# Transformer with MoE, softmax and linear attention, and fp4 feed-forward blocks

A Trainium2 kernel in Tile, and a series of changes to it. Each change is traced through the code, then its result is given.

The residual stream stays in SBUF as the eight tiles `xb`, and each phase normalises rows of it, runs its matmuls and adds the result back. In `fp4_phase` the 32 row tiles are handled as 16 pairs over 18 loop trips: later pairs are fetched and normalised while pair p is multiplied and pairs p - 1 and p - 2 are rounded, turned and projected down. PE builds the gate, up and down products in PSUM, the last of these in the one-slot `acc` bank. ScalarE does the table functions and copies out of PSUM, VectorE the rounding and residual adds, and Pool some multiplies and the indirect fetches of `back`. Those four engines keep the written order in this phase, and the framework adds semaphores for data dependences and for reuse of tile slots.

## The inputs

The reference program's inputs, by name, type and shape:

~~~text
L0_attn_x: float32 [4, 1024, 256]
L0_attn_W_qkv: float32 [768, 256]
L0_attn_W_o: float32 [256, 256]
L0_ffn_W_router: float32 [256, 4]
L0_ffn_W1: float32 [4, 256, 1024]
L0_ffn_b1: float32 [4, 1024]
L0_ffn_Wo: float32 [1024, 256]
L0_ffn_bo: float32 [256]
L0_ffn_ln_gamma: float32 [256]
L0_ffn_ln_beta: float32 [256]
L1_attn_Wqkv: float32 [256, 768]
L1_attn_bqkv: float32 [768]
L1_attn_gamma_q: float32 [256]
L1_attn_beta_q: float32 [256]
L1_attn_gamma_k: float32 [256]
L1_attn_beta_k: float32 [256]
L1_attn_Wo: float32 [256, 256]
L1_attn_bo: float32 [256]
L1_ffn_w_gate: float32 [704, 256]
L1_ffn_w_up: float32 [704, 256]
L1_ffn_w_down: float32 [256, 704]
~~~

## The kernel

This version passes the check below. Parts that the changes do not touch are left out, as marked.

~~~python
import itertools
import math
from contextlib import ExitStack
from types import SimpleNamespace
import numpy as np
import concourse.bass as bass
import concourse.tile as tile
from concourse import mybir
from concourse.masks import make_causal_mask, make_identity
from concourse._compat import with_exitstack
F32 = mybir.dt.float32
BF16 = mybir.dt.bfloat16
U32 = mybir.dt.uint32
I32 = mybir.dt.int32
AF = mybir.ActivationFunctionType
ALU = mybir.AluOpType
AX = mybir.AxisListType
P = 128
NB, T, D = 4, 1024, 256
NT = NB * T
BLK = 512
TPB = BLK // P
NBLK = NT // BLK
KD = D // P
H = 16
HD = D // H
NG = 4
E, FF = 4, 1024
NF = FF // P
TT = NT // P
EB = 256
NE = NT // EB + E - 1
NE2 = NE * EB // P
FI = 704
FIH = FI // 2
NFI = 6
QB = 16
WHOLES = 1.5 * 2.0**23
NEG = -1.0e30
# ... lines 40 to 64 left out
):
    nc = tc.nc
    const = ctx.enter_context(tc.tile_pool(name="const", bufs=1))
    xpool = ctx.enter_context(tc.tile_pool(name="xres", bufs=1))
    small = ctx.enter_context(tc.tile_pool(name="small", bufs=4))
    psum = {}
    def divide_psum(name, singles):
        if psum:
            psum["open"].close()
        psum["open"] = ExitStack()
        psum["pool"] = psum["open"].enter_context(
            tc.tile_pool(name=name, bufs=1, space=bass.MemoryType.PSUM, reuse_waits="tile")
        )
        psum["singles"] = singles
    ctx.callback(lambda: psum["open"].close())
    divide_psum("psum0", 3)
    def pair(which):
        return psum["pool"].tile([P, 2, 512], F32, tag=f"pair{which}", name=f"pair{which}")
    def bank(shape):
        return psum["pool"].tile(shape, F32, tag="bank", name="bank", bufs=psum["singles"])
    def acc_bank(shape):
        return psum["pool"].tile(shape, F32, tag="acc", name="acc", bufs=1)
    def keep_awake(n, after=None):
        idle = bank([P, BLK])
        for _ in range(n):
            if after is None:
                w, t = ones16, ones16.unsqueeze(1).to_broadcast([P, TPB, P])
            else:
                w, t = after, ident.unsqueeze(1).to_broadcast([P, 2, P])
            size = t.shape[1]
            to = idle.rearrange("p (i c) -> p i c", c=P)[:, 0:size]
            tc.keep_in_program_order(nc.tensor.matmul(to, lhsT=w, rhs=t, start=True, stop=True))
    xb = []
    for b in range(NBLK):
        t = xpool.tile([P, TPB, D], F32, tag=f"x{b}", name=f"x{b}")
        xb.append(t)
    def load_x(b):
        nc.sync.dma_start(out=xb[b], in_=x[b * BLK : (b + 1) * BLK, :].rearrange("(i p) d -> p i d", p=P))
    def load(ap, name, eng, pool=const):
        t = pool.tile(list(ap.shape), F32, tag=name, name=name)
        eng.dma_start(out=t, in_=ap)
        return t
    def load_row(ap, name, eng, pool=const):
        t = pool.tile([P, ap.shape[1]], F32, tag=name, name=name)
        eng.dma_start(out=t, in_=ap.broadcast_to([P, ap.shape[1]]))
        return t
    load_x(0)
    wr0 = load(f0_wr, "wr", nc.scalar)
    b1 = const.tile([E * NF, P], F32, tag="b1", name="b1")
# ... lines 114 to 120 left out
    eps5 = const.tile([P, 1], F32, tag="eps5", name="eps5")
    nc.gpsimd.memset(eps5, 1e-5)
    ident = const.tile([P, P], F32, tag="ident", name="ident")
    make_identity(nc, ident)
    ones16 = const.tile([P, P], BF16, tag="ones16", name="ones16")
    nc.gpsimd.memset(ones16, 1.0)
    mask_q = const.tile([P, BLK], BF16, tag="mask_q", name="mask_q")
    keep_kq = const.tile([P, P], F32, tag="keep_kq", name="keep_kq")
    own = const.tile([P, 2, 8, HD + 1], F32, tag="own", name="own")
    parity = const.tile([P, 2], F32, tag="parity", name="parity")
    row1of2 = const.tile([P, 1], F32, tag="row1of2", name="row1of2")
    before16 = const.tile([P, P], BF16, tag="before16", name="before16")
# ... lines 133 to 136 left out
    def counting(name, shape, base, pattern, cm):
        whole = const.tile([P] + shape, U32, tag=name + "u", name=name + "u")
        nc.gpsimd.iota(whole, pattern=pattern, base=base, channel_multiplier=cm)
        t = const.tile([P] + shape, F32, tag=name, name=name)
        nc.vector.tensor_copy(t, whole)
        return t
    along = const.tile([P, P], BF16, tag="along", name="along")
    nc.gpsimd.iota(along, pattern=[[1, P]], base=0, channel_multiplier=0, allow_small_or_imprecise_dtypes=True)
    token = const.tile([P, TT, 2], BF16, tag="token", name="token")
# ... lines 146 to 156 left out
    apart = const.tile([P, E], F32, tag="apart", name="apart")
    apart16 = const.tile([1, TPB, E], BF16, tag="apart16", name="apart16")
# ... lines 159 to 161 left out
    rank = const.tile([P, E], F32, tag="rank", name="rank")
    for e in range(E):
        nc.gpsimd.memset(rank[:, e : e + 1], float(E - e))
    zero1 = const.tile([P, 1], F32, tag="zero1", name="zero1")
    nc.gpsimd.memset(zero1, 0.0)
    dram = ctx.enter_context(tc.tile_pool(name="dram", bufs=1, space=bass.MemoryType.DRAM))
    attn = ExitStack()
    apool = attn.enter_context(tc.tile_pool(name="attn", bufs=1, reuse_waits="tile"))
    vas = [apool.tile([P, T // P, H, 32], F32, tag=f"va{i}", name=f"va{i}") for i in range(2)]
    low = [apool.tile([P, TPB, NG, 32], F32, tag=f"low{i}", name=f"low{i}") for i in range(2)]
# ... lines 172 to 197 left out
    def over_tiles(row):
        return row.unsqueeze(1).to_broadcast([P, TPB, D])
    def inverse_roots(dst, src, eps):
        n = src.shape[1]
        v = small.tile([P, TPB], F32, tag="root_v", name="root_v")[:, 0:n]
        u = small.tile([P, TPB], F32, tag="root_u", name="root_u")[:, 0:n]
        y = small.tile([P, TPB], F32, tag="root_y", name="root_y")[:, 0:n]
        nc.vector.tensor_scalar(v, src, eps, None, ALU.add)
        nc.vector.tensor_scalar(y.bitcast(I32), v.bitcast(I32), -0.5, float(0x5F3759DF), ALU.mult, ALU.add)
        for step in range(3):
            nc.vector.scalar_tensor_tensor(u, y, -0.5, y, ALU.mult, ALU.mult)
            nc.vector.tensor_tensor(u, u, v, ALU.mult)
            nc.vector.scalar_tensor_tensor(dst if step == 2 else y, u, 1.5, y, ALU.add, ALU.mult)
    def norm_block(dst, src, eps, last=None, roots=None):
        n = src.shape[1]
        mv = small.tile([P, TPB, 2], F32, tag="mv", name="mv")
        for i in range(n):
            st = small.tile([P, 6], F32, tag="st", name="st")
            nc.vector.bn_stats(st, src[:, i, :])
            nc.vector.bn_aggr(mv[:, i, :], st)
        rstd = small.tile([P, TPB], F32, tag="rstd", name="rstd")
        if roots is nc.vector:
            inverse_roots(rstd[:, 0:n], mv[:, 0:n, 1], eps)
        else:
            std = small.tile([P, TPB], F32, tag="std", name="std")
            nc.scalar.activation(std[:, 0:n], mv[:, 0:n, 1], AF.Sqrt, bias=eps)
            nc.vector.reciprocal(rstd[:, 0:n], std[:, 0:n])
        if last is nc.scalar:
            off = small.tile([P, TPB], F32, tag="off", name="off")
# ... lines 227 to 232 left out
        for i in range(n):
            nc.vector.tensor_scalar(
                dst[:, i, :], src[:, i, :], mv[:, i, 0:1], rstd[:, i : i + 1], ALU.subtract, ALU.mult
            )
    def transpose_block(dst, src):
        for k in range(KD):
            pt = bank([P, BLK])
            for i in range(TPB):
                nc.tensor.transpose(pt[:, bass.ts(i, P)], src[:, i, bass.ts(k, P)], ident)
            nc.scalar.copy(dst[:, k, :], pt)
    b1T = const.tile([P, E, NF], F32, tag="b1T", name="b1T")
# ... lines 244 to 247 left out
    def moe_phase(tag, between, router=None):
        y_d = dram.tile([NE * EB, D], F32, tag=f"y_d{tag}", name=f"y_d{tag}")
        y_at = const.tile([P, TT], U32, tag=f"y_at{tag}", name=f"y_at{tag}")
        with tc.tile_pool(name=f"moe{tag}", bufs=2, reuse_waits="tile") as wp, tc.tile_pool(
            name=f"sort{tag}", bufs=1
        ) as sp:
            if router is None:
                router = moe_router(
                    lambda: wp.tile([P, TPB, D], F32, tag="xn", name="xn"),
                    lambda: wp.tile([P, KD, BLK], F32, tag="xnT", name="xnT"),
                    lambda: wp.tile([P, TPB, 3, P], BF16, tag="marks", name="marks", bufs=1),
# ... lines 259 to 279 left out
        def fetch_back(pool, t0, n):
            back = pool.tile([P, n, D], F32, tag="back", name="back", bufs=4)
            for i in range(n):
                nc.gpsimd.indirect_dma_start(
                    back[:, i, :], None, y_d[:, :], bass.IndirectOffsetOnAxis(y_at[:, t0 + i : t0 + i + 1], 0)
                )
            return back
        def give_back(pool, b, pinned):
            for i in range(TPB):
                back = fetch_back(pool, b * TPB + i, 1)
                pinned(nc.vector.tensor_tensor(xb[b][:, i, :], xb[b][:, i, :], back[:, 0, :], ALU.add))
        give_back.fetch = fetch_back
        return give_back
    def moe_router(new_xn, new_xnT, new_marks):
        xn_d = dram.tile([NT, D], F32, tag="xn_d", name="xn_d", bufs=2)
        hot = const.tile([P, NBLK, TPB + 1, E], BF16, tag="hot", name="hot")
        nc.gpsimd.memset(hot[:, 0, TPB, :], 0.0)
        ranks = const.tile([P, TT], F32, tag="ranks", name="ranks")
        inv = const.tile([P, 2, P], F32, tag="inv", name="inv")
        held = {}
        def norm(b):
            xn = new_xn()
            norm_block(xn, xb[b], eps5, nc.scalar, nc.vector)
            nc.sync.dma_start(out=xn_d[b * BLK : (b + 1) * BLK, :].rearrange("(i p) d -> p i d", p=P), in_=xn)
            held["xn", b] = xn
        def turn(b):
            if ("xn", b) not in held:
                norm(b)
            held["xnT", b] = new_xnT()
            transpose_block(held["xnT", b], held.pop(("xn", b)))
        def choose(b):
# ... lines 311 to 317 left out
            top = small.tile([P, TPB], F32, tag="top", name="top")
            nc.vector.tensor_reduce(top, pl, AX.X, ALU.max)
            lg = small.tile([P, TPB, E], F32, tag="lg", name="lg")
# ... lines 321 to 330 left out
        def count(b):
# ... lines 332 to 345 left out
            lg = small.tile([P, TPB, E], F32, tag="lg", name="lg")
# ... lines 347 to 349 left out
            c = small.tile([P, TPB], F32, tag="c", name="c")
# ... lines 351 to 353 left out
            q = small.tile([P, TPB], F32, tag="q", name="q")
# ... lines 355 to 367 left out
        def invert(b):
            marks = held.pop(("marks", b))
            pv = bank([P, 2, P])
            for i in range(TPB):
                nc.tensor.matmul(
                    pv, lhsT=marks[:, i, 0, :], rhs=marks[:, i, 1:3, :], start=(i == 0), stop=(i == TPB - 1)
                )
            if b:
                nc.vector.tensor_tensor(inv, pv, inv, ALU.add)
            else:
                nc.vector.tensor_copy(inv, pv)
        def steps(b, ahead=None):
            def first():
                turn(b)
                if ahead is not None:
                    norm(ahead)
            def second():
                choose(b)
                if b:
                    invert(b - 1)
            return [first, second, lambda: count(b)]
# ... lines 389 to 391 left out
    def moe_plan(sp, hot, ranks, inv, y_at):
        def plan(name, shape, dtype=F32):
            return sp.tile([P] + shape, dtype, tag=name, name=name)
# ... lines 395 to 457 left out
    def moe_tile(wp, s, xn_d, y_d, wf0, w1_at, ids, b1s):
        w1 = wp.tile([P, KD * FF], F32, tag="w1", name="w1", bufs=3)
        nc.gpsimd.indirect_dma_start(w1, None, w1_rows, bass.IndirectOffsetOnAxis(w1_at[:, s : s + 1], 0))
        nj = EB // P
        xg = wp.tile([P, nj, D], F32, tag="xg", name="xg", bufs=4)
# ... lines 463 to 471 left out
        xgT = wp.tile([P, KD, EB], F32, tag="xgT", name="xgT")
# ... lines 473 to 476 left out
        for half in range(2):
            pg = pair("AB"[half]).rearrange("p a (c t) -> p (a c) t", t=EB)
            gt = wp.tile([P, NF // 2, EB], F32, tag="gT", name="gT", bufs=4)
# ... lines 480 to 491 left out
        y = wp.tile([P, nj, D], F32, tag="y", name="y")
# ... lines 493 to 509 left out
    def softmax_phase(give_back):
        with tc.tile_pool(name="sm1", bufs=1, reuse_waits="tile") as w1p, tc.tile_pool(
            name="sm2", bufs=2, reuse_waits="tile"
        ) as wp, tc.manual_schedule(engines={mybir.EngineType.PE}):
            held = {
                "q": [w1p.tile([P, T], F32, tag=f"qT{i}", name=f"qT{i}") for i in range(2)],
                "k": [w1p.tile([P, T], F32, tag=f"kT{i}", name=f"kT{i}") for i in range(3)],
# ... lines 517 to 523 left out
            idle = small.tile([P, 1], F32, tag="idle", name="idle")
# ... lines 525 to 535 left out
            def first(hb):
                for _ in range(KD):
                    yield next(values[hb])
                for step in softmax_project(wp, 0, held, hb):
                    yield step()
                softmax_spread(1, held)
                for _ in range(TPB):
                    yield next(values[hb])
# ... lines 544 to 559 left out
            for n in range(last + 1):
# ... lines 561 to 586 left out
                if n == last - 2:
                    router = moe_router(
                        lambda: wp.tile([P, TPB, D], F32, tag="xn", name="xn"),
                        lambda: w1p.tile([P, KD, BLK], F32, tag="xnT", name="xnT", bufs=2),
                        lambda: wp.tile([P, TPB, 3, P], BF16, tag="marks", name="marks", bufs=1),
# ... lines 592 to 609 left out
            out = softmax_out(b, (4, 5, 6, 7), held)
            for step in (out[0], choose, *out[1:], lambda: router.norm(7), count):
                step()
            keep_awake(10)
# ... lines 614 to 618 left out
    def softmax_fetch(wp, b, hb, held, give_back):
        held["back", b, hb] = [give_back.fetch(wp, (2 * b + hb) * TPB + i, 1) for i in range(TPB)]
    def softmax_inputs(wp, b, hb, held):
        xn = wp.tile([P, TPB, D], F32, tag="xn", name="xn")
        for i, back in enumerate(held.pop(("back", b, hb))):
            x1 = xb[2 * b + hb][:, i, :]
            add = nc.vector.tensor_tensor(x1, x1, back[:, 0, :], ALU.add)
            tc.keep_in_program_order(add)
        norm_block(xn, xb[2 * b + hb], eps5, None if b else nc.scalar)
        held["xn", b, hb] = xn
    def softmax_values(w1p, b, hb, held):
        held["xnT", b, hb] = xnT = w1p.tile([P, KD, BLK], F32, tag="xnT", name="xnT", bufs=2)
        va = vas[b % 2]
        xn = held.pop(("xn", b, hb))
        for k in range(KD):
            pt = bank([P, BLK])
# ... lines 635 to 653 left out
    def softmax_sums(wp, b, c, qb, held):
        few = small.tile([P, 8 * BLK // P], F32, tag="few", name="few")
        def spread(d):
            return d.rearrange("h (r c) -> (h r) c", c=8 * BLK // P)
        def fetch():
            nc.sync.dma_start(out=few, in_=spread(held["den", b, c, qb]))
        def invert():
            inv_d = dram.tile([8, BLK], F32, tag="inv_d", name="inv_d", bufs=3)
            tc.keep_in_program_order(nc.vector.reciprocal(few, few))
            nc.sync.dma_start(out=spread(inv_d), in_=few)
            held["rden", b, c, qb] = rden = wp.tile([P, BLK], F32, tag="den", name="den", bufs=3)
            for h in range(8):
                nc.sync.dma_start(out=rden[h * HD : (h + 1) * HD, :], in_=inv_d[h : h + 1, :].broadcast_to([HD, BLK]))
        def multiply():
            yT = held["yT", b, c, qb]
            tc.keep_in_program_order(nc.vector.tensor_tensor(yT, yT, held.pop(("rden", b, c, qb)), ALU.mult))
        return fetch, invert, multiply
    def softmax_quotients(b, c, qb, held):
        def divide(i):
            yT, den = held["yT", b, c, qb], held["den", b, c, qb]
            s = bass.ts(i, P)
            nc.vector.reciprocal(den[:, s], den[:, s])
            nc.vector.tensor_tensor(yT[:, s], yT[:, s], den[:, s], ALU.mult)
        return [lambda i=i: divide(i) for i in range(TPB)]
    def softmax_out(b, which, held):
        def project(i):
            qb = i // TPB
            po = bank([P, D])
            for k in range(KD):
                nc.tensor.matmul(
                    po,
                    lhsT=held["yT", b, k, qb][:, bass.ts(i % TPB, P)],
                    rhs=wo0[:, k, :],
# ... lines 687 to 689 left out
            res = xb[2 * b + qb][:, i % TPB, :]
            nc.vector.tensor_tensor(res, po, res, ALU.add)
        return [lambda i=i: project(i) for i in which]
    def softmax_project(wp, n, held, only=None):
        b, g = divmod(n, NG)
        def project(hb, which):
# ... lines 696 to 704 left out
            qk = wp.tile([P, BLK], F32, tag="qk", name="qk", bufs=4)
# ... lines 706 to 708 left out
        return [
            lambda hb=hb, which=which: project(hb, which)
            for hb in ((0, 1) if only is None else (only,))
            for which in (1, 0)
        ]
    def softmax_spread(n, held):
        for hb in range(2):
            for which, dst in ((1, held["k"][n % 3]), (0, held["q"][n % 2])):
                qk = held.pop(("qk", n, hb, which), None)
                if qk is None:
                    continue
                at = (n % 2) * 64
                nc.sync.dma_start(
                    out=dst.rearrange("(a two) c -> a two c", two=2)[:, 0, bass.ts(hb, BLK)],
                    in_=qk[at : at + 64, :],
                )
    def softmax_maxima(wp, n, qb, held):
        lo = low[qb]
        parts = {}
        def item(i, c):
            qT, kT = held["q"][n % 2], held["k"][n % 3]
            qt = qb * TPB + i
            cols = min(BLK, (qt + 1) * P - c * BLK)
            def scores(h):
                rows = bass.ts(h, 32)
                ps = bank([P, BLK])
                nc.tensor.matmul(
                    ps[:, 0:cols],
                    lhsT=qT[rows, bass.ts(qt, P)],
                    rhs=kT[rows, c * BLK : c * BLK + cols],
                    start=True,
                    stop=True,
                )
                return ps
            def least(h, ps):
                if c < qb:
                    if i not in parts:
                        parts[i] = small.tile([P, NG], F32, tag="part", name="part")
                    nc.vector.tensor_reduce(parts[i][:, h : h + 1], ps[:, 0:cols], AX.X, ALU.max, negate=True)
                    return
                seen = wp.tile([P, BLK], BF16, tag="seen", name="seen")
                nc.vector.tensor_tensor_reduce(
# ... lines 751 to 753 left out
                    scale=-1.0,
                    scalar=parts[i][:, h : h + 1] if qb else -NEG,
                    op0=ALU.add,
                    op1=ALU.min,
# ... lines 758 to 761 left out
    def softmax_quad(item):
        pss = [item.scores(h) for h in range(NG)]
        for h in range(NG):
            item.least(h, pss[h])
    def softmax_shift(wp, held, n, qb):
        pt = bank([P, BLK])
        for i in range(TPB):
            nc.tensor.transpose(pt[:, bass.ts(i, P)], low[qb][:, i].rearrange("p j c -> p (j c)"), ident)
        held["less", n, qb] = less = wp.tile([P, BLK], F32, tag="less", name="less", bufs=3)
        nc.vector.tensor_tensor(less, pt, held["q"][n % 2][:, bass.ts(qb, BLK)], ALU.add)
    def softmax_exponentials(wp, n, va, held, maxima, others, late, timed):
# ... lines 773 to 780 left out
        def products(qb, kt, c0, last, exs):
# ... lines 782 to 791 left out
            if kt == last:
                ys = wp.tile([P, BLK], F32, tag="ys", name="ys")
# ... lines 794 to 796 left out
                if g % 2 == 0:
                    held["yT", b, c, qb] = wp.tile([P, BLK], F32, tag="yT", name="yT", bufs=6)
                    held["den", b, c, qb] = (
                        dram.tile([8, BLK], F32, tag="den_d", name="den_d", bufs=3)
                        if detour
                        else wp.tile([P, BLK], F32, tag="den", name="den", bufs=3)
# ... lines 803 to 810 left out
        def some(s):
# ... lines 812 to 820 left out
            while others and credit[0] > 0.99:
                credit[0] -= 1
                others.pop(0)()
        before = None
        for s, (qb, kt, c0, last) in enumerate(steps):
            item = maxima.pop(0) if maxima else None
            exs = []
            pss = [bank([P, BLK]) for _ in range(NG)]
# ... lines 829 to 837 left out
            for a in range(2):
                ex = wp.tile([P, 2, BLK], F32, tag="ex", name="ex", bufs=4)
# ... lines 840 to 853 left out
            if item:
                softmax_quad(item)
            if before is not None:
                products(*before)
                if before[0] == 0 and before[1] == before[3]:
                    others += late
            before = (qb, kt, c0, last, exs)
        products(*before)
    HALVES = 1.5 * 2.0**22
    SIXTH = float(np.nextafter(np.float32(1.0 / 6.0), np.float32(1.0)))
    halves = const.tile([P, 1], F32, tag="halves", name="halves")
    nc.gpsimd.memset(halves, -HALVES)
    def fp4(wp, dst, src, n, parts, tag, mul, pinned=lambda ins: ins):
        am, v, m = fp4_scale(wp, src, n, parts, tag, pinned)
        nc.vector.tensor_scalar(m, m, 1.0, HALVES, ALU.max, ALU.mult)
        nc.vector.tensor_tensor(v, v, m, ALU.add)
        nc.vector.tensor_tensor(v, v, m, ALU.subtract)
        mul.tensor_tensor(dst, v, am.unsqueeze(2).to_broadcast([parts, n, QB]), ALU.mult)
    def fp4_scale(wp, src, n, parts, tag, pinned=lambda ins: ins):
        def temp(name, shape):
            t = wp.tile([P] + shape, F32, tag=tag + name, name=tag + name)
            return t[0:parts]
        am = temp("am", [n])
        pinned(nc.vector.tensor_reduce(am, src, AX.X, ALU.max, apply_absolute_value=True))
        nc.vector.tensor_scalar(am, am, SIXTH, 1e-12, ALU.mult, ALU.max)
        rs = temp("rs", [n])
        nc.vector.reciprocal(rs, am)
        v = temp("v", [n, QB])
        nc.vector.tensor_tensor(v, src, rs.unsqueeze(2).to_broadcast([parts, n, QB]), ALU.mult)
        m = temp("m", [n, QB])
        nc.vector.tensor_scalar(m.bitcast(U32), v.bitcast(U32), 0x7F800000, None, ALU.bitwise_and)
        return am, v, m
    def fp4_least(m, parts):
        nc.scalar.activation(m, m, AF.Relu, bias=halves[0:parts], scale=HALVES)
    def fp4_round(v, m):
        flat = [t.rearrange("p n c -> p (n c)") for t in (m, v)]
        nc.vector.scalar_tensor_tensor(flat[1], flat[0], HALVES, flat[1], ALU.add, ALU.add)
        nc.vector.scalar_tensor_tensor(flat[1], flat[0], HALVES, flat[1], ALU.add, ALU.subtract, reverse1=True)
    def blocks_of(ap):
        return ap.rearrange("p (n c) -> p n c", c=QB)
    wgT = const.tile([P, KD, FI], F32, tag="wgT", name="wgT")
    wuT = const.tile([P, KD, FI], F32, tag="wuT", name="wuT")
    wdT = const.tile([P, NFI, D], F32, tag="wdT", name="wdT")
    def down_rows(c):
        c0 = min(c * P, FI - P)
        return slice(c0, c0 + P)
    def fp4_weights(wp):
        pinned = tc.keep_in_program_order
        yield from later_constants()
        r = FI // 8
        for src, dst in ((f1_wg, wgT), (f1_wu, wuT)):
            for part in range(4):
                raw = wp.tile([P, 2 * D], F32, tag="raw", name="raw")[0:r]
                nc.sync.dma_start(out=raw, in_=src[:, part * 2 * D : (part + 1) * 2 * D])
                q = wp.tile([P, NFI * P], F32, tag="q", name="q")[0:r, 0 : 2 * D]
                fp4(wp, blocks_of(q), blocks_of(raw), 2 * D // QB, r, "w", nc.gpsimd, pinned)
                yield
                pt = bank([P, KD, 2, r])
                for k in range(KD):
                    for a in range(2):
                        pinned(
                            nc.tensor.transpose(
                                pt[:, k, a, :], q[:, a * D + k * P : a * D + (k + 1) * P], ident[0:r, 0:r]
                            )
                        )
                pinned(
                    nc.scalar.copy(
                        dst[:, :, part * 2 * r : (part + 1) * 2 * r], pt.rearrange("p k a r -> p k (a r)")
                    )
                )
        for a in range(KD):
            q = wp.tile([P, NFI * P], F32, tag="q", name="q")
            for half in range(2):
                raw = wp.tile([P, 2 * D], F32, tag="raw", name="raw")[:, 0:FIH]
                c0 = half * FIH
                nc.sync.dma_start(out=raw, in_=f1_wd[:, a * FI + c0 : a * FI + c0 + FIH])
                fp4(wp, blocks_of(q[:, c0 : c0 + FIH]), blocks_of(raw), FIH // QB, P, "w", nc.gpsimd, pinned)
                yield
            for c2 in range(2):
                pt = bank([P, 3, P])
                for c in range(3):
                    pinned(nc.tensor.transpose(pt[:, c, :], q[:, down_rows(3 * c2 + c)], ident))
                pinned(nc.scalar.copy(wdT[:, 3 * c2 : 3 * c2 + 3, bass.ts(a, P)], pt))
        nc.gpsimd.memset(wdT[0 : NFI * P - FI, NFI - 1, :], 0.0)
    def fp4_phase(tag, final, fetch=None, later={}):
        np_ = TT // 2
        with tc.tile_pool(name=f"fp4{tag}", bufs=2, reuse_waits="tile") as wp, tc.manual_schedule(
            engines={mybir.EngineType.PE, mybir.EngineType.DVE, mybir.EngineType.Activation, mybir.EngineType.Pool}
        ):
# ... lines 943 to 945 left out
            if fetch:
                keep_awake(50)
                for p in range(2):
                    keep_awake(4, held["back", p][:, 1, 0:P])
            for p in range(2):
                fp4_returned(p, held)
                fp4_statistics(wp, p, held)
                fp4_deviation(wp, p, held)
            if fetch:
# ... lines 955 to 961 left out
            fp4_inputs_scale(wp, 0, held)
            fp4_inputs_rounded(wp, 0, held)
            fp4_inputs_turned(wp, 0, held)
            fp4_inputs_scale(wp, 1, held)
            fp4_returned(2, held)
            fp4_statistics(wp, 2, held)
            fp4_inputs_rounded(wp, 1, held)
            fp4_deviation(wp, 2, held)
            fp4_returned(3, held)
            for p in range(np_ + 2):
                now, before = p < np_, 1 <= p <= np_
                if p in later:
                    later[p]()
                if before:
                    fp4_hidden_begin(wp, p - 1, held)
                    fp4_hidden_rounded(p - 1, 0, held)
                if p + 2 < np_:
                    fp4_offset(wp, p + 2, held)
                if now:
                    fp4_products(wp, p, 0, held)
                if p + 2 < np_:
                    fp4_inputs(wp, p + 2, held)
                if p + 3 < np_:
                    fp4_statistics(wp, p + 3, held)
                if before:
                    fp4_hidden_rounded(p - 1, 1, held)
                if now:
                    fp4_gated(p, 0, held)
                if p >= 2:
                    fp4_down(wp, p - 2, 1, held, final)
                if p + 2 < np_:
                    fp4_inputs_scale(wp, p + 2, held)
                if p + 1 < np_:
                    fp4_inputs_turned(wp, p + 1, held)
                if before:
                    fp4_hidden_turned(wp, p - 1, 0, held)
                if p + 4 < np_:
                    fp4_returned(p + 4, held)
                if p + 5 < np_:
                    fp4_fetch(wp, p + 5, held, fetch)
                if p + 2 < np_:
                    fp4_inputs_rounded(wp, p + 2, held)
                if now:
                    fp4_products(wp, p, 1, held)
                    fp4_gated(p, 1, held)
                if p + 3 < np_:
                    fp4_deviation(wp, p + 3, held)
                if now:
                    h = held.pop(("h", p))
                    held["hs", p] = fp4_scale(wp, blocks_of(h.rearrange("p j f -> p (j f)")), 2 * FI // QB, P, "h")
                if before:
                    fp4_down(wp, p - 1, 0, held, final)
                    fp4_hidden_turned(wp, p - 1, 1, held)
    def fp4_fetch(wp, p, held, fetch):
        if fetch:
            held["back", p] = fetch(wp, 2 * p, 2)
    def fp4_pair(p):
        return xb[p // 2][:, 2 * (p % 2) : 2 * (p % 2) + 2, :]
    def fp4_returned(p, held):
        if ("back", p) in held:
            x2 = fp4_pair(p)
            nc.vector.tensor_tensor(x2, x2, held.pop(("back", p)), ALU.add)
    def fp4_statistics(wp, p, held):
        x2 = fp4_pair(p)
        mv = wp.tile([P, 2, 2], F32, tag="mv2", name="mv2", bufs=3)
        for i in range(2):
            st = small.tile([P, 6], F32, tag="st", name="st")
            nc.vector.bn_stats(st, x2[:, i, :])
            nc.vector.bn_aggr(mv[:, i, :], st)
        held["mv", p] = mv
    def fp4_deviation(wp, p, held):
        std = wp.tile([P, 2], F32, tag="std2", name="std2")
        nc.scalar.activation(std, held["mv", p][:, :, 1], AF.Sqrt, bias=eps5)
        held["std", p] = std
    def fp4_offset(wp, p, held):
        mv, std = held.pop(("mv", p)), held["std", p]
        nc.vector.reciprocal(std, std)
        off = wp.tile([P, 2], F32, tag="off2", name="off2")
        nc.vector.scalar_tensor_tensor(off, mv[:, :, 0], -1.0, std, ALU.mult, ALU.mult)
        held["off", p] = off
    def fp4_inputs(wp, p, held):
        std, off = held.pop(("std", p)), held.pop(("off", p))
        x2 = fp4_pair(p)
        xn = wp.tile([P, 2, D], F32, tag="xn", name="xn")
        for i in range(2):
            nc.scalar.activation(
                xn[:, i, :], x2[:, i, :], AF.Identity, bias=off[:, i : i + 1], scale=std[:, i : i + 1]
            )
        held["xn", p] = xn.rearrange("p i d -> p (i d)")
    def fp4_inputs_scale(wp, p, held):
        held["xs", p] = fp4_scale(wp, blocks_of(held.pop(("xn", p))), 2 * D // QB, P, "x")
    def fp4_inputs_rounded(wp, p, held):
        am, v, m = held.pop(("xs", p))
        fp4_least(m, P)
        fp4_round(v, m)
        xq = wp.tile([P, 2 * D], F32, tag="xq", name="xq")
        n = 2 * D // QB
        nc.vector.tensor_tensor(blocks_of(xq), v, am.unsqueeze(2).to_broadcast([P, n, QB]), ALU.mult)
        held["xq", p] = xq
    def fp4_hidden_begin(wp, p, held):
        am, v, m = held["hs", p]
        n = FI // QB
        for j in range(2):
            fp4_least(m[:, j * n : (j + 1) * n], P)
        held["hq", p] = wp.tile([P, 2, FI], F32, tag="hq", name="hq")
    def fp4_hidden_rounded(p, j, held):
        am, v, m = held["hs", p]
        n = FI // QB
        s = slice(j * n, (j + 1) * n)
        fp4_round(v[:, s], m[:, s])
        nc.gpsimd.tensor_tensor(
            blocks_of(held["hq", p][:, j]), v[:, s], am[:, s].unsqueeze(2).to_broadcast([P, n, QB]), ALU.mult
        )
    def fp4_inputs_turned(wp, p, held):
        xq = held.pop(("xq", p))
        pt = bank([P, KD, 2, P])
        for k in range(KD):
            for j in range(2):
                nc.tensor.transpose(pt[:, k, j, :], xq[:, j * D + k * P : j * D + (k + 1) * P], ident)
        xqT = wp.tile([P, KD, 2, P], F32, tag="xqT", name="xqT")
        nc.scalar.copy(xqT, pt)
        held["xqT", p] = xqT
    def fp4_products(wp, p, j, held):
        if j == 0:
            held["h", p] = wp.tile([P, 2, FI], F32, tag="h", name="h")
        prods = []
        for which, w in (("A", wgT), ("B", wuT)):
            pg = pair(which)
            for half in range(2):
                for k in range(KD):
                    nc.tensor.matmul(
                        pg[:, half, 0:FIH],
                        lhsT=held["xqT", p][:, k, j, :],
                        rhs=w[:, k, half * FIH : (half + 1) * FIH],
                        start=(k == 0),
                        stop=(k == KD - 1),
                    )
            prods.append(pg[:, :, 0:FIH])
        h2 = held["h", p][:, j].rearrange("p (a f) -> p a f", f=FIH)
        nc.scalar.activation(h2, prods[0], AF.Silu)
        held["up", p, j] = (h2, prods[1])
    def fp4_gated(p, j, held):
        h2, up = held.pop(("up", p, j))
        nc.vector.tensor_tensor(h2, up, h2, ALU.mult)
    def fp4_hidden_turned(wp, p, j, held):
        hqT = wp.tile([P, NFI, P], F32, tag="hqT", name="hqT")
        for c2 in range(2):
            pt = bank([P, 3, P])
            for c in range(3):
                nc.tensor.transpose(pt[:, c, :], held["hq", p][:, j, down_rows(3 * c2 + c)], ident)
            nc.scalar.copy(hqT[:, 3 * c2 : 3 * c2 + 3, :], pt)
        held["hqT", p, j] = hqT
    def fp4_down(wp, p, j, held, final):
        hqT = held.pop(("hqT", p, j))
        t = 2 * p + j
        po = acc_bank([P, D])
        for c in range(NFI):
            nc.tensor.matmul(po, lhsT=hqT[:, c, :], rhs=wdT[:, c, :], start=(c == 0), stop=(c == NFI - 1))
        res = xb[t // TPB][:, t % TPB, :]
        nc.vector.scalar_tensor_tensor(res, po, 0.5, res, ALU.mult, ALU.add)
        if final:
            nc.sync.dma_start(out=out[t * P : (t + 1) * P, :], in_=res)
    def linear_phase():
        with tc.tile_pool(name="lin1", bufs=1, reuse_waits="tile") as cp, tc.tile_pool(
            name="lin", bufs=2, reuse_waits="tile"
        ) as wp, tc.manual_schedule(engines={mybir.EngineType.PE}):
            vas = [cp.tile([P, H, 32], F32, tag=f"va1{i}", name=f"va1{i}") for i in range(4)]
            state = cp.tile([P, KD, 8, 32], F32, tag="state", name="state")
# ... lines 1130 to 1133 left out
            def products(n):
                if n % TPB == 0:
                    linear_inputs(wp, n // TPB, held)
                linear_products(wp, n, vas[n % 4], held)
# ... lines 1138 to 1155 left out
    def linear_inputs(wp, b, held):
        xn = wp.tile([P, TPB, D], F32, tag="xn", name="xn")
        norm_block(xn, xb[b], eps5)
        nc.gpsimd.tensor_tensor(xb[b], xb[b], over_tiles(bo1), ALU.add)
        xnT = wp.tile([P, KD, BLK], F32, tag="xnT", name="xnT")
        transpose_block(xnT, xn)
        held["xnT"] = xnT
    def linear_products(wp, n, va, held):
# ... lines 1164 to 1175 left out
        qk = wp.tile([P, 2, D], F32, tag="qk", name="qk", bufs=3)
        nc.vector.tensor_tensor(qk.rearrange("p a d -> p (a d)"), pqk, bqkv1[:, 0 : 2 * D], ALU.add)
        mv = small.tile([P, 2, 2], F32, tag="mv1", name="mv1")
        for a in range(2):
            st = small.tile([P, 6], F32, tag="st1", name="st1")
            nc.vector.bn_stats(st, qk[:, a, :])
            nc.vector.bn_aggr(mv[:, a, :], st)
        std = small.tile([P, 2], F32, tag="std1", name="std1")
# ... lines 1184 to 1199 left out
        ker = wp.tile([P, 2, D], F32, tag="ker", name="ker", bufs=3)
        nc.scalar.activation(ker, qk, AF.Square)
        held["ker", n] = ker
    def linear_turn(wp, n, held):
# ... lines 1204 to 1208 left out
        fkT = wp.tile([P, KD, P], F32, tag="fkT", name="fkT")
        nc.scalar.copy(fkT, pt[:, 1])
        fqT2 = wp.tile([P, KD, 2, P], F32, tag="fqT2", name="fqT2")
        for par in range(2):
            nc.scalar.activation(fqT2[:, :, par, :], pt[:, 0], AF.Copy, scale=parity[:, par : par + 1])
        fqT = wp.tile([P, KD, P], F32, tag="fqT", name="fqT")
        nc.scalar.copy(fqT, pt[:, 0])
        held["turned", n] = (fkT, fqT2, fqT)
    def linear_scores(wp, n, va, state, held):
        first = n % (T // P) == 0
        fkT, fqT2, fqT = held.pop(("turned", n))
        ker = held.pop(("ker", n))
        pss = [pair(which) for which in "AB"]
        for g in range(KD):
# ... lines 1223 to 1231 left out
        sc = wp.tile([P, 4, KD, 2, P], F32, tag="sc", name="sc")
        for a in range(2):
            nc.vector.tensor_tensor(
                sc[:, 2 * a : 2 * a + 2].rearrange("p r g e t -> p (r g e) t"),
                pss[a].rearrange("p r (s t) -> p (r s) t", t=P),
                keep_kq.unsqueeze(1).to_broadcast([P, 8, P]),
                ALU.mult,
            )
# ... lines 1240 to 1250 left out
        if (n + 1) % (T // P):
# ... lines 1252 to 1262 left out
            else:
                add = wp.tile([P, KD, 8, HD + 1], F32, tag="add", name="add")
# ... lines 1265 to 1268 left out
    def linear_values(wp, n, va, held):
        first = n % (T // P) == 0
        sc, acc = held.pop(("sums", n))
        for g in range(NG):
            for j in range(4):
# ... lines 1274 to 1281 left out
        yt = wp.tile([P, NG, P], F32, tag="yt", name="yt")
        nc.scalar.copy(yt, acc)
        held["yt", n] = yt
    def linear_out(wp, n, held):
        yt = held.pop(("yt", n))
        py = bank([P, NG, P])
        for g in range(NG):
            nc.tensor.transpose(py[:, g, :], yt[:, g, :], ident)
        pyh = py.rearrange("p g (j c) -> p (g j) c", c=32)
        den = small.tile([P, H], F32, tag="den", name="den")
        nc.vector.tensor_scalar(den, pyh[:, :, HD], 1e-6, None, ALU.add)
        nc.vector.reciprocal(den, den)
        yn = wp.tile([P, D], F32, tag="yn", name="yn")
        nc.vector.tensor_tensor(
            yn.rearrange("p (h c) -> p h c", c=HD),
            pyh[:, :, 0:HD],
            den.unsqueeze(2).to_broadcast([P, H, HD]),
            ALU.mult,
        )
        held["yn", n] = yn
    def linear_back(wp, n, held):
        yn = held.pop(("yn", n))
        pt = bank([P, KD, P])
        for k in range(KD):
            nc.tensor.transpose(pt[:, k, :], yn[:, bass.ts(k, P)], ident)
        yT = wp.tile([P, KD, P], F32, tag="yT", name="yT")
        nc.scalar.copy(yT, pt)
        held["yT", n] = yT
    def linear_project(wp, n, held):
        yT = held.pop(("yT", n))
        po = bank([P, D])
        for k in range(KD):
            nc.tensor.matmul(po, lhsT=yT[:, k, :], rhs=wo1[:, k, :], start=(k == 0), stop=(k == KD - 1))
        res = xb[n // TPB][:, n % TPB, :]
        nc.vector.tensor_tensor(res, po, res, ALU.add)
    with tc.tile_pool(name="wq", bufs=1, reuse_waits="tile") as wp:
        give_back = moe_phase(0, fp4_weights(wp))
    wqk0 = apool.tile([P, KD, 2, 2, P], F32, tag="wqk0", name="wqk0")
# ... lines 1320 to 1332 left out
    with tc.tile_pool(name="linw", bufs=1, reuse_waits="tile") as lw:
        wqkv1, wo1, bqkv1, gam1, bet1, bo1 = (
            lw.tile([P] + list(ap.shape[1:]), F32, tag=name, name=name)
# ... lines 1336 to 1346 left out
        loads += [(t, ap.broadcast_to([P, ap.shape[1]])) for t, ap in ((bet1, a1_beta), (bo1, a1_bo))]
        later = {i + 3: lambda t=t, ap=ap: nc.scalar.dma_start(out=t, in_=ap) for i, (t, ap) in enumerate(loads)}
        fp4_phase(0, False, give_back.fetch, later)
        linear_phase()
    fp4_phase(1, True)
def kernel(**inputs):
# ... lines 1353 to 1356 left out
    def rows(w):
        return w.reshape(-1, P, w.shape[-1]).transpose(1, 0, 2)
# ... lines 1359 to 1387 left out
    for name, v in laid.items():
        v = np.ascontiguousarray(v)
        arrays[f"in_{name}"] = v
        args.append(nc.dram_tensor(f"in_{name}", v.shape, mybir.dt.from_np(v.dtype), kind="ExternalInput").ap())
    args.append(nc.dram_tensor("out", (NT, D), F32, kind="ExternalOutput").ap())
# ... lines 1393 to 1397 left out
~~~

## The check

Each version is built for the chip and then run in the instruction-level simulator with its race detector on. The run must end, and the outputs must be finite and agree with the reference within bounds. A version can fail by a data race (a PSUM bank conflict among them), a semaphore race, a deadlock, NaN or inf, wrong values, a read of memory that it has not written, or a refusal by the build. The simulator fills memory that was never written with NaN and refuses most reads of bytes that still belong to an earlier tile. Tile gives a tile its slot at its first write; tiles of one tag take their slots in the order in which the code first writes them, while other ready work may be reordered; a deadlock over slots is found when the kernel is built.

## Change 1, to the kernel above

This one passes the check and is taken as given; a later change starts from it.

~~~diff
--- before.py
+++ after.py
@@ -869,7 +869,7 @@
         nc.vector.tensor_tensor(v, v, m, ALU.add)
         nc.vector.tensor_tensor(v, v, m, ALU.subtract)
         mul.tensor_tensor(dst, v, am.unsqueeze(2).to_broadcast([parts, n, QB]), ALU.mult)
-    def fp4_scale(wp, src, n, parts, tag, pinned=lambda ins: ins):
+    def fp4_scale(wp, src, n, parts, tag, pinned=lambda ins: ins, between=None):
         def temp(name, shape):
             t = wp.tile([P] + shape, F32, tag=tag + name, name=tag + name)
             return t[0:parts]
~~~

## Change 2, on top of change 1

~~~diff
--- before.py
+++ after.py
@@ -878,6 +878,8 @@
         nc.vector.tensor_scalar(am, am, SIXTH, 1e-12, ALU.mult, ALU.max)
         rs = temp("rs", [n])
         nc.vector.reciprocal(rs, am)
+        if between:
+            between()
         v = temp("v", [n, QB])
         nc.vector.tensor_tensor(v, src, rs.unsqueeze(2).to_broadcast([parts, n, QB]), ALU.mult)
         m = temp("m", [n, QB])
@@ -974,6 +976,9 @@
                     later[p]()
                 if before:
                     fp4_hidden_begin(wp, p - 1, held)
+                if p + 3 < np_:
+                    fp4_statistics(wp, p + 3, held)
+                if before:
                     fp4_hidden_rounded(p - 1, 0, held)
                 if p + 2 < np_:
                     fp4_offset(wp, p + 2, held)
@@ -981,46 +986,52 @@
                     fp4_products(wp, p, 0, held)
                 if p + 2 < np_:
                     fp4_inputs(wp, p + 2, held)
-                if p + 3 < np_:
-                    fp4_statistics(wp, p + 3, held)
                 if before:
                     fp4_hidden_rounded(p - 1, 1, held)
                 if now:
                     fp4_gated(p, 0, held)
                 if p >= 2:
-                    fp4_down(wp, p - 2, 1, held, final)
+                    fp4_down(wp, p - 2, 1, held)
                 if p + 2 < np_:
                     fp4_inputs_scale(wp, p + 2, held)
                 if p + 1 < np_:
                     fp4_inputs_turned(wp, p + 1, held)
                 if before:
                     fp4_hidden_turned(wp, p - 1, 0, held)
+                if p >= 2:
+                    fp4_residual(p - 2, 1, held, final)
+                if p + 2 < np_:
+                    fp4_inputs_rounded(wp, p + 2, held)
                 if p + 4 < np_:
-                    fp4_returned(p + 4, held)
+                    fp4_returned(p + 4, held, nc.gpsimd)
                 if p + 5 < np_:
                     fp4_fetch(wp, p + 5, held, fetch)
-                if p + 2 < np_:
-                    fp4_inputs_rounded(wp, p + 2, held)
                 if now:
                     fp4_products(wp, p, 1, held)
                     fp4_gated(p, 1, held)
                 if p + 3 < np_:
                     fp4_deviation(wp, p + 3, held)
+                if before:
+                    fp4_down(wp, p - 1, 0, held)
+                residual = (lambda: fp4_residual(p - 1, 0, held, final)) if before else None
                 if now:
                     h = held.pop(("h", p))
-                    held["hs", p] = fp4_scale(wp, blocks_of(h.rearrange("p j f -> p (j f)")), 2 * FI // QB, P, "h")
+                    held["hs", p] = fp4_scale(
+                        wp, blocks_of(h.rearrange("p j f -> p (j f)")), 2 * FI // QB, P, "h", between=residual
+                    )
+                elif before:
+                    residual()
                 if before:
-                    fp4_down(wp, p - 1, 0, held, final)
                     fp4_hidden_turned(wp, p - 1, 1, held)
     def fp4_fetch(wp, p, held, fetch):
         if fetch:
             held["back", p] = fetch(wp, 2 * p, 2)
     def fp4_pair(p):
         return xb[p // 2][:, 2 * (p % 2) : 2 * (p % 2) + 2, :]
-    def fp4_returned(p, held):
+    def fp4_returned(p, held, engine=nc.vector):
         if ("back", p) in held:
             x2 = fp4_pair(p)
-            nc.vector.tensor_tensor(x2, x2, held.pop(("back", p)), ALU.add)
+            engine.tensor_tensor(x2, x2, held.pop(("back", p)), ALU.add)
     def fp4_statistics(wp, p, held):
         x2 = fp4_pair(p)
         mv = wp.tile([P, 2, 2], F32, tag="mv2", name="mv2", bufs=3)
@@ -1056,7 +1067,7 @@
         fp4_round(v, m)
         xq = wp.tile([P, 2 * D], F32, tag="xq", name="xq")
         n = 2 * D // QB
-        nc.vector.tensor_tensor(blocks_of(xq), v, am.unsqueeze(2).to_broadcast([P, n, QB]), ALU.mult)
+        nc.gpsimd.tensor_tensor(blocks_of(xq), v, am.unsqueeze(2).to_broadcast([P, n, QB]), ALU.mult)
         held["xq", p] = xq
     def fp4_hidden_begin(wp, p, held):
         am, v, m = held["hs", p]
@@ -1111,12 +1122,15 @@
                 nc.tensor.transpose(pt[:, c, :], held["hq", p][:, j, down_rows(3 * c2 + c)], ident)
             nc.scalar.copy(hqT[:, 3 * c2 : 3 * c2 + 3, :], pt)
         held["hqT", p, j] = hqT
-    def fp4_down(wp, p, j, held, final):
+    def fp4_down(wp, p, j, held):
         hqT = held.pop(("hqT", p, j))
-        t = 2 * p + j
         po = acc_bank([P, D])
         for c in range(NFI):
             nc.tensor.matmul(po, lhsT=hqT[:, c, :], rhs=wdT[:, c, :], start=(c == 0), stop=(c == NFI - 1))
+        held["down", p, j] = po
+    def fp4_residual(p, j, held, final):
+        po = held.pop(("down", p, j))
+        t = 2 * p + j
         res = xb[t // TPB][:, t % TPB, :]
         nc.vector.scalar_tensor_tensor(res, po, 0.5, res, ALU.mult, ALU.add)
         if final:
~~~

The change splits `fp4_down` into matmuls and a later `fp4_residual`, emits `fp4_statistics` earlier, and puts the `xq` multiply and the loop's `fp4_returned` add on `nc.gpsimd`. Two things are to be checked: whether every `acc` tile is read by its `fp4_residual` before the next `fp4_down` reuses the single slot, and whether Pool's fixed order of multiply, add and `fp4_fetch` leaves no circular wait.

`acc_bank` has `bufs=1`. Trip p writes `fp4_down(wp, p - 2, 1, held)`, then `fp4_residual(p - 2, 1, held, final)`, then `fp4_down(wp, p - 1, 0, held)`, whose residual runs at `between()` inside `fp4_scale`. PE and DVE keep that order, so every slot wait points at an earlier DVE read. At p = 16 `elif before:` calls `residual()`, and p = 17 takes pair 15, j = 1, so all 32 tiles are added. The earlier `fp4_statistics` leaves two of three `mv2` slots live before `fp4_offset`, and pair p + 3 had its add in trip p - 1, or before the loop for pair 3.

On Pool the `xq` multiply for pair p + 2 waits for `fp4_round`, written just ahead, and for the slot of pair p, read by `fp4_inputs_turned` in trip p - 1, or before the loop for pair 0. The add for pair p + 4 waits for a fetch issued earlier. `fp4_fetch` for pair p + 5 follows, when every earlier `back` tile has its add ahead in the order. The calls before the loop keep `engine=nc.vector`, so no fetch there waits for an add behind it on Pool. No circle closes.

Verdict: it passes the check.

Result: the version passed the check.

## Change 3, on top of change 2

~~~diff
--- before.py
+++ after.py
@@ -998,14 +998,14 @@
                     fp4_inputs_turned(wp, p + 1, held)
                 if before:
                     fp4_hidden_turned(wp, p - 1, 0, held)
-                if p >= 2:
-                    fp4_residual(p - 2, 1, held, final)
+                if p + 4 < np_:
+                    fp4_returned(p + 4, held)
+                if p + 5 < np_:
+                    fp4_fetch(wp, p + 5, held, fetch)
                 if p + 2 < np_:
                     fp4_inputs_rounded(wp, p + 2, held)
                 if p + 4 < np_:
-                    fp4_returned(p + 4, held, nc.gpsimd)
-                if p + 5 < np_:
-                    fp4_fetch(wp, p + 5, held, fetch)
+                    fp4_returned(p + 4, held)
                 if now:
                     fp4_products(wp, p, 1, held)
                     fp4_gated(p, 1, held)
@@ -1028,10 +1028,10 @@
             held["back", p] = fetch(wp, 2 * p, 2)
     def fp4_pair(p):
         return xb[p // 2][:, 2 * (p % 2) : 2 * (p % 2) + 2, :]
-    def fp4_returned(p, held, engine=nc.vector):
+    def fp4_returned(p, held):
         if ("back", p) in held:
             x2 = fp4_pair(p)
-            engine.tensor_tensor(x2, x2, held.pop(("back", p)), ALU.add)
+            nc.vector.tensor_tensor(x2, x2, held.pop(("back", p)), ALU.add)
     def fp4_statistics(wp, p, held):
         x2 = fp4_pair(p)
         mv = wp.tile([P, 2, 2], F32, tag="mv2", name="mv2", bufs=3)
~~~

The change replaces the loop's `fp4_residual(p - 2, 1, held, final)` with `fp4_returned` and `fp4_fetch`, keeps another `fp4_returned` after `fp4_inputs_rounded`, and returns that add to `nc.vector`. Two things are to be checked: whether the second `fp4_returned(p + 4, held)` leaves `xb` with each `back` added exactly once, and whether every `held["down", p, j]` reaches `xb` and, when `final`, `out`.

The first `fp4_returned(p + 4, held)` runs `held.pop(("back", p))` for pair p + 4. `fp4_fetch(wp, p + 5, held, fetch)` then stores a different key, so the second call finds `("back", p) in held` false and emits nothing. Each `back` is added exactly once, on `nc.vector`.

`fp4_down(wp, p - 2, 1, held)` still runs for p = 2 to 17 and stores `held["down", p, j]` with j = 1 for 16 pairs. The only calls of `fp4_residual` left are made by the lambda, with j = 0. Nothing pops the j = 1 entries, so DVE never reads those `acc` tiles, and the slot passes on after the matmuls alone.

In `fp4_phase(1, True)` the store to `out` stands inside `fp4_residual`. Row tiles t = 2p + 1 are never stored: 16 × 128 = 2,048 rows, from row 128 of the first sequence, keep the fill of unwritten memory, which is NaN. `fp4_phase(0, ...)` also loses the odd tiles' term in `xb`, but that only makes finite values wrong. The unwritten rows decide.

Verdict: it produces NaN or inf.

Result: the version produced NaN or inf.

~~~text
output 0 (4, 1024, 256): relative error nan (under 2e-2 is asked for); farthest at (0, 128, 0): nan for -5.065301418304443; 524288 of 1048576 elements are not finite
~~~

## Change 4, to the kernel above

~~~diff
--- before.py
+++ after.py
@@ -1056,7 +1056,7 @@
         fp4_round(v, m)
         xq = wp.tile([P, 2 * D], F32, tag="xq", name="xq")
         n = 2 * D // QB
-        nc.vector.tensor_tensor(blocks_of(xq), v, am.unsqueeze(2).to_broadcast([P, n, QB]), ALU.mult)
+        nc.gpsimd.tensor_tensor(blocks_of(xq), v, am.unsqueeze(2).to_broadcast([P, n, QB]), ALU.mult)
         held["xq", p] = xq
     def fp4_hidden_begin(wp, p, held):
         am, v, m = held["hs", p]
~~~

The change moves the multiply that writes `xq` in `fp4_inputs_rounded` from `nc.vector` to `nc.gpsimd`. Two things are to be checked: whether all operands of that multiply, `v`, the broadcast `am` and `xq`, lie in memory that GpSimd can access, and whether its place in Pool's fixed order, among `fp4_fetch` and the `hq` multiplies, leaves no circular wait over the slots of `xq` and `back`.

`v` and `am` come from `temp` in `fp4_scale`, which calls `wp.tile`, and `xq` comes from `wp.tile` too. That pool is opened without a `space`, so all three lie in SBUF. The Trainium skill, on its page "PSUM — Partial Sum Buffer", bars GpSimd from PSUM, and no operand is there.

Pool's order in trip p is the two `hq` multiplies of pair p - 1, the fetch of pair p + 5, and the `xq` multiply of pair p + 2. At the fetch, `fp4_returned(p + 4, held)` already stands ahead on DVE, so every earlier `back` tile has its add earlier in the order. The multiply waits for `fp4_round`, written ahead of it, and for one of two `xq` slots; pair p's tile was read by `fp4_inputs_turned` in trip p - 1, or before the loop for pair 0.

Before the loop, pairs 0 to 4 share four slots. The fifth needs pair 0's add, which DVE does ahead of `fp4_inputs_scale(wp, 0, held)`, and the `keep_awake` matmuls that read pair 0's tile ahead of that add; neither needs `xq`. No circle exists.

Verdict: it passes the check.

Result: the version passed the check.

## Change 5, to the kernel above

~~~diff
--- before.py
+++ after.py
@@ -974,6 +974,9 @@
                     later[p]()
                 if before:
                     fp4_hidden_begin(wp, p - 1, held)
+                if p + 3 < np_:
+                    fp4_statistics(wp, p + 3, held)
+                if before:
                     fp4_hidden_rounded(p - 1, 0, held)
                 if p + 2 < np_:
                     fp4_offset(wp, p + 2, held)
~~~

The change adds a call of `fp4_statistics(wp, p + 3, held)` between `fp4_hidden_begin` and `fp4_hidden_rounded`, and keeps the existing later call. Two things are to be checked: whether the three `mv2` slots suffice for the tiles written before `fp4_offset` reads the `mv` of pair `p + 2`, and whether pair `p + 3` of `xb` already includes its `back` rows when the added call reads it.

Tag `mv2` has `bufs=3`. Trip p now writes two such tiles for pair p + 3, and the second replaces the first in `held["mv", p]`. The first takes the slot of pair p + 2's first tile, which only its `bn_aggr` writes touched. The second takes the slot of the last tile of pair p + 1, whose last reader `fp4_offset` ran in trip p - 1. When `fp4_offset(wp, p + 2, held)` runs, at most the mean it pops and the new first tile are live: no more than two of three slots. At p = 0 the slots belong to pairs 0 to 2, and pairs 0 and 1 were already normalised, since `fp4_inputs_scale` has popped their `xn`.

Pair p + 3 of `xb` gets its `back` rows from `fp4_returned(p + 4, held)` in trip p - 1, and pair 3 from `fp4_returned(3, held)` before the loop. Both calls of trip p come after that add. In between, no residual add touches the pair, since `fp4_down` reaches only pairs p - 2 and p - 1. Both calls therefore compute the same statistics, and `fp4_deviation` reads the second.

Verdict: it passes the check.

Result: the version passed the check.

## Change 6, on top of change 2

~~~diff
--- before.py
+++ after.py
@@ -1000,12 +1000,12 @@
                     fp4_hidden_turned(wp, p - 1, 0, held)
                 if p >= 2:
                     fp4_residual(p - 2, 1, held, final)
+                if p + 5 < np_:
+                    fp4_fetch(wp, p + 5, held, fetch)
                 if p + 2 < np_:
                     fp4_inputs_rounded(wp, p + 2, held)
                 if p + 4 < np_:
-                    fp4_returned(p + 4, held, nc.gpsimd)
-                if p + 5 < np_:
-                    fp4_fetch(wp, p + 5, held, fetch)
+                    fp4_returned(p + 4, held)
                 if now:
                     fp4_products(wp, p, 1, held)
                     fp4_gated(p, 1, held)
~~~

The change emits `fp4_fetch(wp, p + 5, held, fetch)` ahead of `fp4_inputs_rounded` and `fp4_returned(p + 4, held)`, and lets that add run on the default `nc.vector`. Two things are to be checked: whether a `back` slot can be free for pair `p + 5` before the add of pair `p + 4` is emitted, and whether that add is ordered before `fp4_statistics` reads the same pair of `xb`.

Tag `back` has `bufs=4`, and each pair takes one tile. When trip p emits the fetch of pair p + 5, pairs up to p + 3 already had their adds, in earlier trips or in the four calls before the loop. Only pair p + 4 is still unread, so the fetch makes two live tiles in four slots. The slot four tiles back belonged to pair p + 1, whose add is long ahead in DVE's order. Pool therefore waits for nothing behind it, and the `xq` multiply that follows needs only work written earlier: `fp4_round` on DVE and, for its slot, pair p's transposes on PE.

`fp4_returned(p + 4, held)` now writes pair p + 4 of `xb` on DVE in trip p. `fp4_statistics(wp, p + 3, held)` reads that pair in trip p + 1, also on DVE, and `fp4_inputs` on ScalarE in trip p + 2. The Trainium skill, on its page "VectorE: DVE Perf Modes", says that DVE order alone does not make a read after write safe. The framework tracks `xb` and adds the wait, so both readers see the sum. The add waits for a fetch issued one trip earlier, or before the loop for pair 4.

Verdict: it passes the check.

Result: the version passed the check.
